# A change to a kernel

A Trainium2 kernel in raw Bass. Each change is traced through the code before it is run; then its result is given, and at the end why.

## The inputs

From the reference program:

~~~python
kernel_name = 'mk_adj_seq_d2_adj_r2_1f9991'
~~~

The reference program's inputs, by name, type and shape:

~~~text
x: float32 [16, 512, 256]
adj: int32 [16, 512, 512]
L0_gnn_Wq: float32 [2, 128, 256]
L0_gnn_bq: float32 [2, 128]
L0_gnn_Wk: float32 [2, 128, 256]
L0_gnn_bk: float32 [2, 128]
L0_gnn_Wc: float32 [2, 256, 256]
L0_gnn_ln_g: float32 [2, 256]
L0_gnn_ln_b: float32 [2, 256]
L1_gnn_Wq: float32 [256, 256]
L1_gnn_bq: float32 [256]
L1_gnn_Wk: float32 [256, 256]
L1_gnn_bk: float32 [256]
L1_gnn_Wv: float32 [256, 256]
L1_gnn_bv: float32 [256]
L1_gnn_Wo: float32 [256, 256]
L1_gnn_bo: float32 [256]
L1_gnn_gamma: float32 [256]
L1_gnn_beta: float32 [256]
~~~

## The kernel

This version passes the check below. Parts that the changes do not touch are left out, as marked.

~~~python
from contextlib import ExitStack
import concourse.bass as bass
from concourse import mybir
P = 128
NB, N, D = 16, 512, 256
F = 128
H, HD = 8, 32
NT = N // P
DC = D // P
LN_EPS = 1e-5
L0_SCALE = float(F) ** -0.5 / 256
L1_SCALE = float(HD) ** -0.5 / 256
MASKED = -1e33
UP = 16.0
NONE_LEFT = 1e28
SUM_FLOOR = 0.5
LOOP_SLOTS = [("H", 3, "i"), ("H", 4, "i"), ("H", 5, "i"), ("L", 0, "i+2"), ("H", 6, "i"), ("H", 7, "i"),
              ("H", 0, "i+1"), ("H", 1, "i+1"), ("H", 2, "i+1"), ("L", 1, "i+2")]
LOOPS = NB - 2
LOOP_TILES = len(LOOP_SLOTS) * NT
TAIL_SLOTS = [("H", h, "i") for h in range(3, 8)] + [("H", h, "i+1") for h in range(8)]
AHEAD = 4
PT_RING = 5
MASKS = 3
SBANKS = 3
LOOP_JOBS = [
# ... lines 27 to 34 left out
    ("V", (0, 2), "i+1", 0, (18, 37)),
    ("QH", (2, 0), "i+1", 1, (19, 21)),
    ("N", None, "i+2", 0, (18,)),
    ("R", None, "i", 1, (22,)),
    ("OG", (1, 2), "i", 1, (22, 24, 26)),
    ("QK", (0, 2), "i+2", 1, (27, 28)),
    ("M", None, "i+3", 0, (29,)),
    ("M", None, "i+3", 1, (32,)),
    ("XW", (1, 0), "i+2", 1, (30, 35)),
    ("WO", (0, 2), "i", 0, (32, 34)),
    ("AV", (1, 2), "i+2", 1, (38, 39, None, None)),
]
PRO_BLOCKS = [
    (3, [("L", 0, 0), ("L", 0, 1)],
# ... lines 49 to 83 left out
TAIL_JOBS = [
# ... lines 85 to 100 left out
PRO_TILES = NT * sum(len(slots) for _, slots, _, _ in PRO_BLOCKS)
PROMPT = {("QK", 1, 0, 0), ("QK", 1, 0, 1), ("W", 0, 1, 0), ("AV", 0, 0, 2), ("AV", 0, 0, 3), ("X", 0, 1, 0),
          ("X", 0, 1, 1), ("QK", 0, 1, 0), ("QK", 0, 1, 1), ("AV", 1, 0, 2), ("AV", 1, 0, 3), ("X", 0, 2, 0),
          ("X", 0, 2, 1), ("QH", 0, 0, 0), ("QH", 0, 0, 1)}
PARTS = {"AV": 4, "OG": 3, "R": 1, "N": 1, "S": 1, "B": 1, "Z": 1, "U": 1, "C": 1, "D": 1, "M": 1}
PRO_SLOTS = sum(len(slots) for _, slots, _, _ in PRO_BLOCKS)
LOOP_COPIES = [(), (3,), (3,), (), (3,), (), (1, 3), (3,), (), ()]
PRO_COPIES, TAIL_COPIES = [(3,)] * (PRO_SLOTS - 3) + [(1, 3)] * 3, [(3,)] * 5 + [(1, 3)] * 8
DVE_COPIES = PRO_COPIES + LOOP_COPIES * LOOPS + TAIL_COPIES
def graph_attention(nc, x, adj, l0, l1, out):
    fp32, fp16, bf16, i32 = mybir.dt.float32, mybir.dt.float16, mybir.dt.bfloat16, mybir.dt.int32
    ALU, ACT = mybir.AluOpType, mybir.ActivationFunctionType
    ALONG = mybir.AxisListType.X
# ... lines 114 to 117 left out
    with ctx:
        def sb(name, shape, dt=fp32):
            return ctx.enter_context(nc.sbuf_tensor(name, shape, dt))
        def sem(name):
            return ctx.enter_context(nc.semaphore(name))
        wq0 = sb("wq0", [P, 2, 2, DC, F], fp16)
        wk0 = sb("wk0", [P, 2, 2, DC, F], fp16)
        wc0 = sb("wc0", [P, 2, 2, DC, D], fp16)
# ... lines 126 to 128 left out
        wo1 = sb("wo1", [P, DC, D])
        wo_h = sb("wo_h", [P, 2, DC, D], fp16)
        bq0 = sb("bq0", [P, 2])
        bk0 = sb("bk0", [P, 2])
        bq1 = sb("bq1", [P, DC])
        bk1 = sb("bk1", [P, DC])
        gain_up = sb("gain_up", [P, 2, DC])
        gain_c = sb("gain_c", [P, 2, DC])
        shift_c = sb("shift_c", [P, 2, DC])
        bx1 = sb("bx1", [P, D], fp16)
        mean_64 = sb("mean_64", [P, P], fp16)
        bv1 = sb("bv1", [P, D])
        bv_wide = sb("bv_wide", [P, DC, P])
        gain = sb("gain", [P, 3, D])
        shift = sb("shift", [P, 3, D])
        ident = sb("ident", [P, P])
        minus_half = sb("minus_half", [P, NT])
        x0 = sb("x0", [P, NT, D])
        x1 = sb("x1", [P, NT, D])
        x2 = sb("x2", [P, NT, D])
        adj_t = sb("adj_t", [P, NT, N], i32)
# ... lines 150 to 157 left out
        y_l = sb("y_l", [P, NT, D])
# ... lines 159 to 164 left out
        ot = sb("ot", [P, 2, N])
        ot_h = sb("ot_h", [P, 2, 2, N], fp16)
        y_f = sb("y_f", [P, NT, D])
        masked_s = sb("masked_s", [P, 4, N])
        probs = sb("probs", [P, 4, N])
        nm_l = sb("nm_l", [P, 2, NT])
        nm_h = sb("nm_h", [P, H, NT])
        sum_l = sb("sum_l", [P, 2, NT, 2])
        sum_h = sb("sum_h", [P, H, NT])
        some_l = sb("some_l", [P, NT])
        r_l = sb("r_l", [P, NT])
        r_h = sb("r_h", [P, 4, NT])
        r_wide = ot[:, 1].rearrange("p (t h d) -> p t h d", t=NT, h=4)
        stats = {s: sb(f"stats_{s}", [P, NT, 6]) for s in "LF"}
        moments = {s: sb(f"moments_{s}", [P, NT, 3]) for s in "LF"}
        minus_mean = {s: sb(f"minus_mean_{s}", [P, NT]) for s in "LF"}
        var_eps = {s: sb(f"var_eps_{s}", [P, NT]) for s in "LF"}
# ... lines 182 to 193 left out
        ps_s = [ctx.enter_context(nc.psum_tensor(f"ps_s{n}", [P, N], fp32)) for n in range(SBANKS)]
        ps_t = [ctx.enter_context(nc.psum_tensor(f"ps_t{n}", [P, NT, P], fp32)) for n in range(2)]
        ps_j = [ctx.enter_context(nc.psum_tensor(f"ps_j{n}", [P, N], fp32)) for n in range(3)]
        bounce = nc.dram_tensor("bounce", [DC, 4, HD, 4, N], fp16).ap()
        weights_in = sem("weights_in")
        ident_zero, ident_in, half_in = sem("ident_zero"), sem("ident_in"), sem("half_in")
        mean_in, bo_added, bx1_hi = sem("mean_in"), sem("bo_added"), sem("bx1_hi")
        pt_lo_ready, xw_hi = sem("pt_lo_ready"), sem("xw_hi")
        x_in, x1_in, adj1_in = sem("x_in"), sem("x1_in"), sem("adj1_in")
        adj_in = [sem(f"adj_in{h}") for h in range(2)]
        mask_ready = sem("mask_ready")
        scores_done, masked, exps = sem("scores_done"), sem("masked"), sem("exps")
        transposed, copied_act, copied_dve = sem("transposed"), sem("copied_act"), sem("copied_dve")
# ... lines 207 to 214 left out
        bias_sums, bias_ready = sem("bias_sums"), sem("bias_ready")
# ... lines 216 to 224 left out
        some_ready, r_l_ready = sem("some_ready"), sem("r_l_ready")
# ... lines 226 to 236 left out
        ln_done = {s: sem(f"ln_done_{s}") for s in "LF"}
        xres_ready, out_stored = sem("xres_ready"), sem("out_stored")
        last_rows, last_stored = sem("last_rows"), sem("last_stored")
        floors_in = sem("floors_in")
        waits_passed = sem("waits_passed")
        FIRST = 2
# ... lines 243 to 245 left out
        N_BIASES_IN = 3
        N_WEIGHTS_IN = 2 + 2 * 3
        def slots_before(i):
            return sum(len(slots) for _, slots, _, _ in PRO_BLOCKS) + len(LOOP_SLOTS) * i
        def nth(b, l):
            if isinstance(b, int) and b + l == 1:
                return 2 if l else 1
            return 2 * b + l
        def l_buffer(b, l):
            return 1 if isinstance(b, int) and (b, l) == (1, 0) else l
        def sums_buffer(b, l):
            return b if early(b, 2) else l
        def y_of(b, l):
            return y_turn if isinstance(b, int) and (b, l) == (1, 0) else y_l
        def q_and_k(b, l):
            if isinstance(b, int) and (b, l) == (1, 0):
                return xt2[:, 0], xt2[:, 1]
            return qt0[:], kt0[:]
        def by_dve(q, r):
            return r in DVE_COPIES[q]
        def copied(q, r):
            mine = [t for t in range(NT) if by_dve(q, t) == by_dve(q, r)]
            by_dve_before = sum(map(len, DVE_COPIES[:q]))
            before = by_dve_before if by_dve(q, r) else NT * q - by_dve_before
            return copied_dve if by_dve(q, r) else copied_act, before + mine.index(r) + 1
        def pt_of(b, n):
            return pt_h[:, (H * b + n) % PT_RING]
        def scores_bank(pos):
            return pos % SBANKS if pos < LOOP_TILES - 1 else 1
        def scores_since(pos):
            return next(d for d in range(1, LOOP_TILES) if scores_bank((pos - d) % LOOP_TILES) == scores_bank(pos))
        def dma_turn(b, l):
            return (None, 1)[b] + l if b < 2 else nth(b, l) - 1
        def wait_xt(eng, b, l):
            if b == 0:
                eng.wait_ge(x_lo, 2 * (l + 1))
            else:
                eng.wait_ge(xt_in, 16 * dma_turn(b, l))
        def wait_xt2(eng, b):
            if b == 0:
                eng.wait_ge(x_lo, 6)
            else:
                eng.wait_ge(xt2_in, 16 * b)
        def x_parts(l, half):
            return [xt2[:, a, half] if l == 2 else xt[:, l_buffer(0, l), a, half] for a in range(2)]
        def x_tile(b):
            return x2 if isinstance(b, int) and b == 1 else x0
        def x_loaded(b):
            if early(b, 2):
                return (x_in, 16) if b == 0 else (x1_in, 16)
            return x_in, 16 * b
        def adj_tile(b, h):
            return (adj_next if b == 1 else adj_t)[:, 2 * h:2 * h + 2]
        def adj_loaded(b, h):
            return (adj1_in, 32) if b == 1 else (adj_in[h], 16 * max(b, 1))
        def in_pairs(b):
            return b < NB - 1
        def early(count, n):
            return isinstance(count, int) and count < n
        def settle(eng):
            eng.sem_inc(waits_passed, 1)
        def program(walk):
            q, last = 0, {}
            for n, (ahead, slots, pre, jobs) in enumerate(PRO_BLOCKS):
                after = ("H", 3, 0) if n == len(PRO_BLOCKS) - 1 else None
                b_ = block(q, slots, pre=pre, jobs=jobs, last=last, after=after, at=q * NT - PRO_TILES, ahead=ahead,
                           prev=PRO_BLOCKS[n - 1][1][-1] if n else None)
                walk(b_)
                q += len(slots)
                last = b_.in_bank
            from_prologue = last
            def named(rows, i):
                graph_of = {"i": i, "i+1": i + 1, "i+2": i + 2, "i+3": i + 3}
                rows = [tuple(graph_of.get(v, v) if isinstance(v, str) else v for v in row) for row in rows]
                return [row for row in rows if NB not in row[2:3]]
            def before_loop_body(i):
                if i == 0:
                    return from_prologue
                return {bank: occupants for bank, occupants in block(0, (), jobs=named(LOOP_JOBS, i - 1)).in_bank.items()}
            for i in range(LOOPS):
                walk(block(slots_before(i), named(LOOP_SLOTS, i), jobs=named(LOOP_JOBS, i),
                           last=before_loop_body(i), before=True, after=("H", 3, i + 1), prev=("L", 1, i + 1)))
            i = LOOPS
            walk(block(slots_before(i), named(TAIL_SLOTS, i), jobs=named(TAIL_JOBS, i),
                       last=before_loop_body(i), before=True, prev=("L", 1, i + 1)))
        class block:
            def __init__(self, q0, slots, pre=(), jobs=(), last=(), before=False, after=None, at=0, ahead=AHEAD, prev=None):
                self.q0, self.slots, self.before, self.after, self.at = q0, slots, before, after, at
                self.n, self.ahead, self.prev = len(slots) * NT, ahead, prev
# ... lines 335 to 345 left out
            def occupy(self, name, banks, b, l, half):
                if banks is None:
                    return ()
                if name == "B":
                    before = sum((self.in_bank.get(bank, ()) for bank in banks), ())
                    self.in_bank.update({bank: ((name, b, l, 0),) for bank in banks})
                    return before
                side = half // 2 if name in ("AV", "OG") else half
                before = self.in_bank.get(banks[side], ())
                self.in_bank[banks[side]] = ((name, b, l, side),)
                return before
            def tile(self, k):
                s, r = k // NT, k % NT
                if s < 0:
                    return None if self.prev is None else (self.q0 + s, r, *self.prev, None)
                pos = (self.at + k) % LOOP_TILES
                if s < len(self.slots):
                    return (self.q0 + s, r, *self.slots[s], pos)
                return None if self.after is None else (self.q0 + s, r, *self.after, pos)
            def tiles_at(self, k, ahead):
                first = not self.before and k == 0
                ks = range(0 if first else k + ahead, k + ahead + 1)
                return [t for t in map(self.tile, ks) if t is not None]
            def slot_of(self, kind, n, b):
                for s, (kind_, n_, b_) in enumerate(self.slots):
                    same_graph = b is b_ or (isinstance(b, int) and isinstance(b_, int) and b == b_)
                    if (kind_, n_) == (kind, n) and same_graph:
                        return self.q0 + s
                return self.q0 - 1
            def late_jobs(self, k):
                def prompt(j):
                    return (j[0], *j[2:5]) in PROMPT
                got = [j for j in self.jobs.get(k - 1, ()) if not prompt(j)]
                return got + [j for j in self.jobs.get(k, ()) if k >= self.n - 1 or prompt(j)]
        PART_PAIRS = ((0, 0), (0, 1), (1, 0))
# ... lines 381 to 392 left out
        def _(sp):
            def load_adj(b, h):
                if not early(b, 2):
                    sp.wait_ge(mask_ready, 2 * (0 if early(b, 3) else b - 1) + h + 1)
                    settle(sp)
                sp.dma_start(adj_tile(b, h), adj_v[b][:, 2 * h:2 * h + 2]).then_inc(adj_loaded(b, h)[0], 16)
            def load_raw(name, src, done_in):
                sp.dma_start(raw[name].rearrange("p (c e) -> p c e", c=DC),
                             src.rearrange("(c p) e -> p c e", p=P)).then_inc(done_in, 16)
            def load_layer(l, done_in):
                for name, src, width in (("wq0", l0["Wq"], F), ("wk0", l0["Wk"], F), ("wc0", l0["Wc"], D)):
                    sp.dma_start(raw[name][:, l * DC * width:(l + 1) * DC * width].rearrange("p (c f) -> p c f", c=DC),
                                 src[l].rearrange("(c p) f -> p c f", p=P)).then_inc(done_in, 16)
            def load_x(b):
                if not early(b, 2):
                    sp.wait_ge(y_ready["L"], 2 * nth(0 if early(b, 3) else b - 1, 0) + 2)
                    settle(sp)
                sp.dma_start(x_tile(b)[:], x_v[b]).then_inc(x_loaded(b)[0], 16)
            def turn_x(b, l):
                L = nth(b, l)
# ... lines 413 to 429 left out
            def turn_x2(b):
                sp.wait_ge(ys_ready, dma_turn(b, 1))
                settle(sp)
                if not early(b, 1):
                    sp.wait_ge(done["V"], 2 * b)
                    settle(sp)
                    sp.wait_ge(done["K"], DC * b)
                    settle(sp)
                sp.dma_start_transpose(xt2[:].rearrange("p a c (t n) -> p (a c t) n", n=P),
                                       ys[:].rearrange("p a c t k -> p (a c t k)")).then_inc(xt2_in, 16)
# ... lines 440 to 459 left out
            for dst, src in ((bq0, l0["bq"]), (bk0, l0["bk"])):
                sp.dma_start(dst[:], src).then_inc(biases0_in, 16)
            load_x(1)
            load_adj(0, 0)
            load_adj(0, 1)
            for dst, src in ((gain_c[:].rearrange("p l c -> p (l c)"), l0["g_c"]),
                             (shift_c[:].rearrange("p l c -> p (l c)"), l0["b_c"])):
                sp.dma_start(dst, src).then_inc(weights1_in, 16)
            load_layer(1, weights1_in)
            for name, src in (("wq1", l1["Wq"]), ("wk1", l1["Wk"]), ("wv1", l1["Wv"])):
                load_raw(name, src, weights1_in)
            turn_x(1, 0)
            for dst, src in ((bq1, l1["bq"]), (bk1, l1["bk"])):
                sp.dma_start(dst[:], src).then_inc(biases_in, 16)
            sp.dma_start(bv1[:], l1["bv"].partition_broadcast(P)).then_inc(biases_in, 16)
            load_adj(1, 0)
# ... lines 476 to 509 left out
            for t in range(NT):
                sp.wait_ge(last_rows, t + 1)
                sp.dma_start(out_v[NB - 1][:, t], y_f[:, t]).then_inc(last_stored, 16)
            sp.wait_ge(last_stored, 16 * NT)
        @blk.gpsimd
        def _(pool):
            pool.memset(ident[:], 1.0).then_inc(ident_zero, 1)
            pool.memset(minus_half[:], -0.5).then_inc(half_in, 1)
            pool.memset(sum_l[:, :, :, 1:2], SUM_FLOOR).then_inc(floors_in, 1)
            for s in "LF":
                pool.memset(moments[s][:, :, 2:3], LN_EPS).then_inc(floors_in, 1)
            pool.memset(mean_64[:], 1.0 / 64).then_inc(mean_in, 1)
            pool.wait_ge(ident_zero, 1)
            pool.affine_select(out=ident[:], in_=ident[:], compare_op=ALU.is_equal, fill=0.0, base=0,
                               pattern=[[-1, P]], channel_multiplier=1).then_inc(ident_in, 1)
            def rstd_of(s, c):
                pool.wait_ge(moments_ready[s], c + 1)
                pool.tensor_tensor(rstd[s][:], var_eps[s][:], minus_half[:], ALU.pow).then_inc(rstd_ready[s], 1)
            def gain_and_shift(s, c, y, norm, dst):
                g = gain[:, norm:norm + 1, :].to_broadcast([P, NT, D])
                h = shift[:, norm:norm + 1, :].to_broadcast([P, NT, D])
                pool.tensor_tensor(dst[:], y[:], g, ALU.mult).then_inc(gained[s], 1)
                pool.wait_ge(gained[s], c + 1)
                if norm == 1 and early(c, 3):
                    pool.wait_ge(shift_ready, 1)
                pool.tensor_tensor(dst[:], dst[:], h, ALU.add).then_inc(ln_done[s], 1)
            def split(src, dst, high, ready, n):
                src = src[:].rearrange("p t (c k) -> p c t k", c=DC)
                pool.tensor_copy(dst[:, 0], src).then_inc(high, 1)
                if ready is not None:
                    pool.wait_ge(high, n + 1)
                    pool.tensor_tensor(dst[:, 1], src, dst[:, 0], ALU.subtract).then_inc(ready, 1)
            def split_x(b):
                pool.wait_ge(*x_loaded(b))
                settle(pool)
                if not early(b, 2):
                    pool.wait_ge(xt_in, 16 * dma_turn(b - 1, 0))
                    settle(pool)
                split(x_tile(b), xs, xs_hi, xs_ready, b - 1)
            def split_y(b, l):
                rstd_of("L", nth(b, l))
                pool.wait_ge(normed["L"], nth(b, l) + 1)
                settle(pool)
                if b == 0:
                    return
                if b > 1:
                    pool.wait_ge(xt2_in, 16 * (b - 1))
                    settle(pool)
                if l == 1:
                    pool.wait_ge(xt_in, 16 * dma_turn(b, 1))
                    settle(pool)
                split(y_of(b, l), ys, ys_hi, ys_ready, dma_turn(b, l) - 1)
            def layer_norm_l0(b, l, dst):
                split_y(b, l)
                gain_and_shift("L", nth(b, l), y_l, l, dst)
            def split_wo():
                pool.tensor_scalar(wo1[:], wo1[:], UP, None, ALU.mult).then_inc(wo_up, 1)
                pool.wait_ge(wo_up, 1)
                pool.tensor_copy(wo_h[:, 0], wo1[:]).then_inc(wo_hi, 1)
                pool.wait_ge(wo_hi, 1)
                pool.tensor_tensor(wo_h[:, 1], wo1[:], wo_h[:, 0], ALU.subtract).then_inc(wo_ready, 1)
            def split_o(b, g):
                pool.wait_ge(ot_ready, FIRST + 2 * b + g + 1)
                settle(pool)
                if not early(b, 1):
                    pool.wait_ge(done["WO"], 2 * b)
                    settle(pool)
                pool.tensor_copy(ot_h[:, 0, g], ot[:, g]).then_inc(ot_hi, 1)
                pool.wait_ge(ot_hi, 2 * b + g + 1)
                pool.tensor_tensor(ot_h[:, 1, g], ot[:, g], ot_h[:, 0, g], ALU.subtract).then_inc(ot_lo, 1)
            def residual(b):
                pool.wait_ge(ln_done["L"], 2 * NB if isinstance(b, int) and b == NB - 1 else 2 * b + 3)
                settle(pool)
                pool.tensor_copy(y_f[:], x2[:]).then_inc(xres_ready, 1)
            def finish(b):
                rstd_of("F", b)
                pool.wait_ge(rstd_ready["F"], b + 1)
                settle(pool)
                for t in range(NT):
                    last = pool.tensor_scalar(y_f[:, t], y_f[:, t], minus_mean["F"][:, t:t + 1],
                                              rstd["F"][:, t:t + 1], ALU.add, ALU.mult)
                last.then_inc(normed["F"], 1)
                pool.wait_ge(normed["F"], b + 1)
                gain_and_shift("F", b, y_f, 2, y_f)
                pool.wait_ge(ln_done["F"], b + 1)
                pool.dma_start(out_v[b], y_f[:]).then_inc(out_stored, 16)
                pool.wait_ge(out_stored, 16 * (b + 1))
            split_x(1)
            pool.wait_ge(weights_in, 16 * N_WEIGHTS_IN)
            split_wo()
            pool.tensor_tensor(shift[:, 1], shift[:, 1], bo1, ALU.add).then_inc(bo_added, 1)
            pool.wait_ge(bo_added, 1)
            layer_norm_l0(0, 0, x1)
            split_y(1, 0)
            split_y(0, 1)
            pool.wait_ge(weights_ready, 3)
            pool.tensor_tensor(y_f[:], y_turn, gain[:, 0:1, :].to_broadcast([P, NT, D]), ALU.mult)\
                .then_inc(gained["L"], 1)
            pool.wait_ge(y_ready["L"], 2 * nth(0, 1) + 2)
            settle(pool)
            pool.wait_ge(gained["L"], nth(1, 0) + 1)
            pool.tensor_tensor(x1[:], y_f[:], shift[:, 0:1, :].to_broadcast([P, NT, D]), ALU.add)\
                .then_inc(ln_done["L"], 1)
            pool.tensor_tensor(x2[:], y_l[:], gain[:, 1:2, :].to_broadcast([P, NT, D]), ALU.mult)\
                .then_inc(gained["L"], 1)
            split_x(2)
            pool.wait_ge(gained["L"], nth(0, 1) + 1)
            pool.wait_ge(shift_ready, 1)
            pool.tensor_tensor(x2[:], x2[:], shift[:, 1:2, :].to_broadcast([P, NT, D]), ALU.add)\
                .then_inc(ln_done["L"], 1)
            for i in range(LOOPS - 1):
                residual(i)
                layer_norm_l0(i + 1, 1, x2)
                split_o(i, 0)
                layer_norm_l0(i + 2, 0, x1)
                split_x(i + 3)
                split_o(i, 1)
                finish(i)
            residual(LOOPS - 1)
            layer_norm_l0(LOOPS, 1, x2)
            split_o(LOOPS - 1, 0)
            layer_norm_l0(LOOPS + 1, 0, x1)
            split_o(LOOPS - 1, 1)
            finish(LOOPS - 1)
            residual(NB - 2)
            layer_norm_l0(NB - 1, 1, x2)
            split_o(NB - 2, 0)
            split_o(NB - 2, 1)
            finish(NB - 2)
            residual(NB - 1)
            rstd_of("F", NB - 1)
        @blk.tensor
        def _(pe):
            def bank(index, occupants):
                for name, b, l, half in occupants:
                    if name == "B":
                        pe.wait_ge(bias_ready, 1)
                    if name == "Z":
                        pe.wait_ge(head_bias_ready, 1)
# ... lines 649 to 669 left out
            def scores(q, r, kind, n, b, pos):
# ... lines 671 to 683 left out
                else:
                    if r == 0 and n % 4 == 0:
                        pe.wait_ge(stacked[n // 4], 16 * 8 * (b + 1))
                    pe.matmul(dst, stack[:, n, 0, r * P:(r + 1) * P], stack[:, n, 1, :],
                              start=True, stop=True).then_inc(scores_done, 1)
            def split_product(dst, lhs, rhs, chunks=DC, more=False):
                terms = [(a, c, e) for e in range(chunks) for a, c in PART_PAIRS]
                for n, (a, c, e) in enumerate(terms):
                    last = pe.matmul(dst, lhs(a, e), rhs(c, e), start=n == 0,
                                     stop=n == len(terms) - 1 and not more)
                return last
            def transposes(q, r, kind, n, b, pos, before_last):
                pe.wait_ge(exps, NT * q + r + 1)
                if before_last is not None and before_last[2] == "L":
                    r_, l, b_ = before_last[1], before_last[3], before_last[4]
                    pe.wait_ge(pt_lo_ready, NT * nth(b_, l) + r_ + 1)
                if not early(NT * q + r, 2):
                    pe.wait_ge(*(copied(q, r - 2) if r >= 2 else copied(q - 1, r + 2)))
                for t in range(NT):
                    last = pe.transpose(ps_t[r % 2][:, t], probs[:, r, t * P:(t + 1) * P], ident[:])
                last.then_inc(transposed, 1)
            def job(name, banks, b, l, half, before, blk_):
                L = nth(b, l)
                def shift_through(sums, n, w, c0, shift_n):
                    for c in range(DC):
                        last = pe.matmul(sums[:, n:n + 1], w(c)[:, c0:c0 + P],
                                         shift_c[:, shift_n, c:c + 1], start=c == 0, stop=c == DC - 1)
                    return last
# ... lines 712 to 766 left out
                if name == "AV":
# ... lines 768 to 773 left out
                    last = split_product(out_bank[:, at:at + D], lambda a, t: pt_l[:, a, t, r * P:(r + 1) * P],
                                         lambda a, t: xw[:, a, t], NT)
                    last.then_inc(done["AV"], 1)
                if name == "XW":
                    wait_xt(pe, b, l)
                    out_bank = bank(banks[half], before)
                    if early(L, 1):
                        pe.wait_ge(weights0_ready, 3)
                    if early(b, 1) and l == 1:
                        pe.wait_ge(bias_ready, 1)
                        pe.wait_ge(weights_ready, 2)
                    for t in range(2):
                        at = (2 * half + t) * P
                        last = split_product(out_bank[:, t * D:(t + 1) * D], lambda a, c: xt[:, l_buffer(b, l), a, c, at:at + P],
                                             lambda a, c: wc0[:, a, l, c], more=l == 1)
                        if l == 1:
                            last = pe.matmul(out_bank[:, t * D:(t + 1) * D], mean_64[:], bx1[:],
                                             start=False, stop=True)
                    last.then_inc(done["XW"], 1)
                if name == "QH":
                    wait_xt2(pe, b)
                    if early(b, 1) and half == 0:
                        pe.wait_ge(weights_in, 16 * N_WEIGHTS_IN)
                        pe.wait_ge(weights_ready, 3)
                    out_bank = bank(banks[half], before)
                    w = (wq1, wk1)[half]
                    last = split_product(out_bank[:], lambda a, c: w[:, a, c, l * P:(l + 1) * P],
# ... lines 801 to 850 left out
            def walk(b_):
                for j in b_.pre:
                    job(*j, b_)
                for k in range(b_.n):
# ... lines 855 to 859 left out
                    transposes(*b_.tile(k), b_.tile(k - 2))
                    for t in ahead:
                        scores(*t)
                    for j in b_.jobs.get(k, ()):
                        job(*j, b_)
            pe.sem_inc(done["RB"], FIRST)
            pe.wait_ge(ident_in, 1)
            pe.wait_ge(mean_in, 1)
            program(walk)
        @blk.scalar
        def _(act):
            def exp(q, r, kind, n, b, pos):
                tile = NT * q + r
                act.wait_ge(masked, tile + 1)
                if not early(tile, 4):
                    act.wait_ge(transposed, tile - 3)
                nm, total = (nm_l, sum_l[:, :, :, 0]) if kind == "L" else (nm_h, sum_h)
                n = sums_buffer(b, n) if kind == "L" else n
                act.activation(probs[:, r], masked_s[:, r], ACT.Exp, bias=nm[:, n, r:r + 1], scale=-1.0,
                               accum_out=total[:, n, r:r + 1]).then_inc(exps, 1)
            def copy_tile(q, r, kind, n, b, pos):
                act.wait_ge(transposed, NT * q + r + 1)
                dst = (pt_l[:, 0] if kind == "L" else pt_of(b, n))[:, :, r * P:(r + 1) * P]
                act.activation(dst, ps_t[r % 2][:], ACT.Copy).then_inc(copied_act, 1)
            def job(name, banks, b, l, half, before, blk_):
                L = nth(b, l)
                if name == "S":
                    act.wait_ge(weights0_in, 16 * N_WEIGHTS0_IN)
                    for full, part, _ in split_weights[0]:
                        act.activation(part(0), full, ACT.Copy, scale=UP).then_inc(weights_hi, 1)
                    act.wait_ge(bias0_ready, 1)
                if name == "W" and half == 0:
                    act.wait_ge(scaled, 1)
                    for full, part, width in split_weights[l]:
                        for c in range(DC):
                            at = slice(c * width, (c + 1) * width)
                            act.activation(part(0)[:, at], full[:, at], ACT.Copy, scale=gain_up[:, l - 1, c:c + 1])\
                                .then_inc(weights_hi, 1)
                if name == "R":
                    act.wait_ge(r_h_ready, 2 * b + l + 1)
                    act.wait_ge(done["RB"], FIRST + 2 * b + l)
                    act.activation(r_wide.rearrange("p t h d -> p h t d"),
                                   r_h[:].unsqueeze(3).to_broadcast([P, 4, NT, HD]), ACT.Copy)\
                        .then_inc(r_wide_ready, 1)
                if banks is None or name in "BCZU":
                    return
                bank = ps_j[banks[half % 2]][:]
                if name == "X":
                    act.wait_ge(x_turned, 2 * l + half + 1)
                    act.activation(x_parts(l, half)[0], bank, ACT.Copy).then_inc(x_hi, 1)
                if name == "QK":
                    act.wait_ge(done["QK"], 2 * L + half + 1)
                    dst, bias = q_and_k(b, l)[half], (bq0, bk0)[half]
                    if early(b, 1) and l == 1:
                        act.wait_ge(bias_ready, 1)
                    act.activation(dst[:, 0], bank, ACT.Identity, bias=bias[:, l:l + 1]).then_inc(qk_hi, 1)
                if name == "XW":
                    act.wait_ge(done["XW"], 2 * L + half + 1)
                    act.activation(xw[:, 0, 2 * half:2 * half + 2].rearrange("p t e -> p (t e)"), bank, ACT.Copy,
                                   scale=1 / UP)\
                        .then_inc(xw_hi, 1)
                if name == "V":
                    act.wait_ge(done["V"], 2 * b + half + 1)
                    act.activation(v1[:, b % 2, 2 * half:2 * half + 2].rearrange("p t d -> p (t d)"), bank, ACT.Copy,
                                   scale=1 / UP).then_inc(v_ready, 1)
                if name == "QH":
                    act.wait_ge(done["QK"[half]], DC * b + l + 1)
                    if not early(b, 1):
                        act.wait_ge(bounced[half][l], 16 * b)
                    bias = (bq1, bk1)[half]
                    if early(b, 1):
                        act.wait_ge(head_bias_ready, 1)
                    act.activation(parts[:, l, 2 * half], bank, ACT.Identity, bias=bias[:, l:l + 1])\
                        .then_inc(hi_ready["QK"[half]], 1)
                if name == "OG" and half == 2:
                    g = l
                    act.wait_ge(done["RB"], FIRST + 2 * b + g + 1)
                    act.wait_ge(ot_ready, FIRST + 2 * b + g)
                    act.activation(rb[:], ps_j[banks[1]][:], ACT.Copy).then_inc(rb_ready, 1)
            def walk(b_):
                for j in b_.pre:
                    job(*j, b_)
                for k in range(b_.n):
                    for t in b_.tiles_at(k, b_.ahead - 2):
                        exp(*t)
                    copy_now(b_, k)
                    for j in b_.late_jobs(k):
                        job(*j, b_)
            def copy_now(b_, k):
                t = b_.tile(k)
                if not by_dve(*t[:2]):
                    copy_tile(*t)
# ... lines 952 to 954 left out
        def _(dve):
# ... lines 956 to 971 left out
            def copy_tile(q, r, kind, n, b, pos):
                dve.wait_ge(transposed, NT * q + r + 1)
                dst = (pt_l[:, 0] if kind == "L" else pt_of(b, n))[:, :, r * P:(r + 1) * P]
                dve.tensor_copy(dst, ps_t[r % 2][:]).then_inc(copied_dve, 1)
            def low_tile(q, r, kind, n, b, pos):
                dve.wait_ge(transposed, NT * q + r + 1)
                dve.wait_ge(*copied(q, r))
                at = slice(r * P, (r + 1) * P)
                low_part(pt_l[:, 1, :, at], ps_t[r % 2][:], pt_l[:, 0, :, at], pt_lo_ready)
            def statistics(s, c, y, half):
# ... lines 982 to 985 left out
                if half == 1:
# ... lines 987 to 993 left out
                    dve.tensor_reduce(var_eps[s][:], moments[s][:, :, 1:3], ALONG, ALU.add)\
                        .then_inc(moments_ready[s], 1)
            def low_part(dst, full, high, ready):
                dve.tensor_tensor(dst, full, high, ALU.subtract).then_inc(ready, 1)
            def low_weights(n, which=range(3)):
                for m, (full, part, width) in enumerate(split_weights[n]):
# ... lines 1000 to 1013 left out
            def make_mask(b, h):
                dve.wait_ge(*adj_loaded(b, h))
                settle(dve)
                dve.tensor_scalar(masks[b % MASKS][:, 2 * h:2 * h + 2], adj_tile(b, h), 0.0, MASKED, ALU.is_equal,
                                  ALU.mult).then_inc(mask_ready, 1)
            def job(name, banks, b, l, half, before, blk_):
                L = nth(b, l)
                if name == "S":
                    low_weights(0)
                    dve.wait_ge(biases0_in, 16 * N_BIASES0_IN)
                    dve.tensor_scalar(bq0[:, 0:1], bq0[:, 0:1], UP, None, ALU.mult)
                    dve.tensor_scalar(bk0[:, 0:1], bk0[:, 0:1], UP, None, ALU.mult).then_inc(bias0_ready, 1)
                    make_mask(0, 0)
                    make_mask(0, 1)
                if name == "D":
                    dve.wait_ge(weights1_in, 16 * N_WEIGHTS1_IN)
                    dve.tensor_scalar(gain_up[:], gain_c[:], UP, None, ALU.mult).then_inc(scaled, 1)
                    dve.tensor_copy(shift_wide, shift_c[:].unsqueeze(3).to_broadcast([P, 2, DC, P]))\
                        .then_inc(wide_ready, 1)
                if name == "B":
                    dve.wait_ge(bias_sums, 1)
                    wide = ps_j[banks[0]][:]
                    sums = wide[:, D:]
                    dve.tensor_tensor(bq0[:, 1:2], bq0[:, 1:2], sums[:, 0:1], ALU.add)
                    dve.tensor_tensor(bk0[:, 1:2], bk0[:, 1:2], sums[:, 1:2], ALU.add).then_inc(bias_added, 1)
                    dve.wait_ge(bias_added, 1)
                    for bias in (bq0[:, 1:2], bk0[:, 1:2]):
                        dve.tensor_scalar(bias, bias, UP, None, ALU.mult)
                    dve.tensor_scalar(bx1[:], wide[:, 0:D], UP, None, ALU.mult).then_inc(bx1_hi, 1)
                    dve.wait_ge(bx1_hi, 1)
                    lower = slice(P // 2, P)
                    dve.scalar_tensor_tensor(bx1[lower], wide[lower, 0:D], UP, bx1[lower], ALU.mult, ALU.subtract)\
                        .then_inc(bias_ready, 1)
                if name == "Z":
                    dve.wait_ge(biases_in, 16 * N_BIASES_IN)
                    dve.wait_ge(head_sums, 1)
                    sums = ps_j[banks[0]]
                    dve.tensor_tensor(bq1[:], bq1[:], sums[:, 0:2], ALU.add)
                    dve.tensor_tensor(bk1[:], bk1[:], sums[:, 2:4], ALU.add).then_inc(head_added, 1)
                    dve.wait_ge(head_added, 1)
                    dve.tensor_scalar(bq1[:], bq1[:], UP, None, ALU.mult)
                    dve.tensor_scalar(bk1[:], bk1[:], UP, None, ALU.mult).then_inc(head_bias_ready, 1)
                if name == "U":
                    dve.wait_ge(bv_sums, 1)
                    dve.tensor_copy(bv_wide[:], ps_j[banks[0]][:, 0:2].unsqueeze(2).to_broadcast([P, DC, P])).then_inc(bv_ready, 1)
                if name == "C":
                    dve.wait_ge(bv_through, 1)
                    dve.wait_ge(bo_added, 1)
                    dve.scalar_tensor_tensor(shift[:, 1], ps_j[banks[0]][:, 0:D], 1 / UP, shift[:, 1], ALU.mult,
                                             ALU.add).then_inc(shift_ready, 1)
                if name == "W" and half:
                    dve.wait_ge(scaled, 1)
# ... lines 1066 to 1074 left out
                        last = dve.tensor_scalar(y[:, t], y[:, t], minus_mean["L"][:, t:t + 1],
                                                 rstd["L"][:, t:t + 1], ALU.add, ALU.mult)
                    last.then_inc(normed["L"], 1)
                    return
                if name == "R":
                    g = l
                    G = 2 * b + g
# ... lines 1082 to 1092 left out
                if name == "QK":
                    dve.wait_ge(qk_hi, 2 * L + half + 1)
                    dst, bias = q_and_k(b, l)[half], (bq0, bk0)[half]
                    dve.scalar_tensor_tensor(dst[:, 1], bank, bias[:, l:l + 1], dst[:, 0],
                                             ALU.add, ALU.subtract).then_inc(qk_ready, 1)
                if name == "XW":
                    dve.wait_ge(xw_hi, 2 * L + half + 1)
                    dve.scalar_tensor_tensor(xw[:, 1, nts], two, 1 / UP, xw[:, 0, nts], ALU.mult,
                                             ALU.subtract).then_inc(xw_ready, 1)
                if name == "AV" and half % 2 == 1:
                    if half == 1:
                        dve.wait_ge(done["AV"], NT * L + 2)
                        dve.wait_ge(exps, NT * (blk_.slot_of("L", l, b) + 1))
                        if early(L, 1):
                            dve.wait_ge(floors_in, 3)
                        dve.tensor_reduce(some_l[:], sum_l[:, sums_buffer(b, l)], ALONG, ALU.max).then_inc(some_ready, 1)
                        dve.wait_ge(some_ready, L + 1)
                        dve.reciprocal(r_l[:], some_l[:]).then_inc(r_l_ready, 1)
                        dve.wait_ge(r_l_ready, L + 1)
                        if (b, l) == (1, 0):
                            dve.wait_ge(bo_added, 1)
                        elif not early(L, 1):
                            dve.wait_ge(gained["L"], 1 if (b, l) == (0, 1) else L)
                        if l == 0:
                            dve.wait_ge(*x_loaded(b))
                        else:
                            dve.wait_ge(ln_done["L"], nth(b, 0) + 1)
                    dve.wait_ge(done["AV"], NT * L + half + 1)
                    src = x1 if l else x_tile(b)
# ... lines 1122 to 1134 left out
                if name == "OG" and half == 2:
                    g = l
                    dve.wait_ge(done["O"], 2 * (2 * b + g + 1))
                    dve.wait_ge(rb_ready, FIRST + 2 * b + g + 1)
                    dve.tensor_tensor(ot[:, g], ps_j[banks[0]][:], rb[:], ALU.mult).then_inc(ot_ready, 1)
                if name == "WO":
                    dve.wait_ge(done["WO"], 2 * b + half + 1)
                    dve.wait_ge(xres_ready, b + 1)
                    dve.scalar_tensor_tensor(y_f[:, nts], two, 1 / UP, y_f[:, nts], ALU.mult,
                                             ALU.add).then_inc(y_ready["F"], 1)
                    statistics("F", b, y_f, half)
            def walk(b_):
                for j in b_.pre:
                    job(*j, b_)
                for k in range(b_.n):
                    for t in b_.tiles_at(k, b_.ahead - 1):
                        mask(*t)
                    t = b_.tile(k)
# ... lines 1153 to 1163 left out
            for t in range(NT):
                dve.scalar_tensor_tensor(y_f[:, t], y_f[:, t], minus_mean["F"][:, t:t + 1], gain[:, 2],
                                         ALU.add, ALU.mult).then_inc(normed["F"], 1)
            dve.wait_ge(rstd_ready["F"], NB)
            for t in range(NT):
                dve.wait_ge(normed["F"], NB - 1 + t + 1)
                dve.scalar_tensor_tensor(y_f[:, t], y_f[:, t], rstd["F"][:, t:t + 1], shift[:, 2],
                                         ALU.mult, ALU.add).then_inc(last_rows, 1)
def kernel(**inputs):
    import numpy as _np
# ... lines 1174 to 1178 left out
    def dram(name, a):
        a = _np.ascontiguousarray(a)
        arrays[name] = a
        return nc.dram_tensor(name, a.shape, _mybir.dt.from_np(a.dtype), kind="ExternalInput").ap()
    def arr(name):
        return _np.asarray(inputs[name])
# ... lines 1185 to 1209 left out
    out = nc.dram_tensor("out_dram", arrays["x_dram"].shape, _mybir.dt.float32, kind="ExternalOutput").ap()
# ... lines 1211 to 1214 left out
~~~

## The check

Each version is built for the chip and then run in the instruction-level simulator with its race detector on. The run must end, and the outputs must be finite and agree with the reference within bounds. A version can fail by a data race, a semaphore race, a deadlock, NaN or inf, wrong values, a read of memory that it has not written, or a refusal by the build. The simulator fills memory that was never written with NaN and refuses most reads of bytes that still belong to an earlier tile.

## Change 1, to the kernel above

~~~diff
--- before.py
+++ after.py
@@ -38,8 +38,8 @@
     ("R", None, "i", 1, (22,)),
     ("OG", (1, 2), "i", 1, (22, 24, 26)),
     ("QK", (0, 2), "i+2", 1, (27, 28)),
-    ("M", None, "i+3", 0, (29,)),
-    ("M", None, "i+3", 1, (32,)),
+    ("M", None, "i+3", 0, (33,)),
+    ("M", None, "i+3", 1, (34,)),
     ("XW", (1, 0), "i+2", 1, (30, 35)),
     ("WO", (0, 2), "i", 0, (32, 34)),
     ("AV", (1, 2), "i+2", 1, (38, 39, None, None)),
@@ -135,8 +135,7 @@
         gain_up = sb("gain_up", [P, 2, DC])
         gain_c = sb("gain_c", [P, 2, DC])
         shift_c = sb("shift_c", [P, 2, DC])
-        bx1 = sb("bx1", [P, D], fp16)
-        mean_64 = sb("mean_64", [P, P], fp16)
+        bx1 = sb("bx1", [P, D])
         bv1 = sb("bv1", [P, D])
         bv_wide = sb("bv_wide", [P, DC, P])
         gain = sb("gain", [P, 3, D])
@@ -169,9 +168,10 @@
         probs = sb("probs", [P, 4, N])
         nm_l = sb("nm_l", [P, 2, NT])
         nm_h = sb("nm_h", [P, H, NT])
-        sum_l = sb("sum_l", [P, 2, NT, 2])
+        sum_l = sb("sum_l", [P, 2, NT, 3])
         sum_h = sb("sum_h", [P, H, NT])
         some_l = sb("some_l", [P, NT])
+        has_l = sb("has_l", [P, 2, NT])
         r_l = sb("r_l", [P, NT])
         r_h = sb("r_h", [P, 4, NT])
         r_wide = ot[:, 1].rearrange("p (t h d) -> p t h d", t=NT, h=4)
@@ -197,7 +197,7 @@
         bounce = nc.dram_tensor("bounce", [DC, 4, HD, 4, N], fp16).ap()
         weights_in = sem("weights_in")
         ident_zero, ident_in, half_in = sem("ident_zero"), sem("ident_in"), sem("half_in")
-        mean_in, bo_added, bx1_hi = sem("mean_in"), sem("bo_added"), sem("bx1_hi")
+        bo_added, shifted = sem("bo_added"), sem("shifted")
         pt_lo_ready, xw_hi = sem("pt_lo_ready"), sem("xw_hi")
         x_in, x1_in, adj1_in = sem("x_in"), sem("x1_in"), sem("adj1_in")
         adj_in = [sem(f"adj_in{h}") for h in range(2)]
@@ -516,9 +516,9 @@
             pool.memset(ident[:], 1.0).then_inc(ident_zero, 1)
             pool.memset(minus_half[:], -0.5).then_inc(half_in, 1)
             pool.memset(sum_l[:, :, :, 1:2], SUM_FLOOR).then_inc(floors_in, 1)
+            pool.memset(sum_l[:, :, :, 2:3], 1.0).then_inc(floors_in, 1)
             for s in "LF":
                 pool.memset(moments[s][:, :, 2:3], LN_EPS).then_inc(floors_in, 1)
-            pool.memset(mean_64[:], 1.0 / 64).then_inc(mean_in, 1)
             pool.wait_ge(ident_zero, 1)
             pool.affine_select(out=ident[:], in_=ident[:], compare_op=ALU.is_equal, fill=0.0, base=0,
                                pattern=[[-1, P]], channel_multiplier=1).then_inc(ident_in, 1)
@@ -532,7 +532,7 @@
                 pool.wait_ge(gained[s], c + 1)
                 if norm == 1 and early(c, 3):
                     pool.wait_ge(shift_ready, 1)
-                pool.tensor_tensor(dst[:], dst[:], h, ALU.add).then_inc(ln_done[s], 1)
+                pool.tensor_tensor(dst[:], dst[:], h, ALU.add).then_inc(shifted if norm == 0 else ln_done[s], 1)
             def split(src, dst, high, ready, n):
                 src = src[:].rearrange("p t (c k) -> p c t k", c=DC)
                 pool.tensor_copy(dst[:, 0], src).then_inc(high, 1)
@@ -559,6 +559,15 @@
                     pool.wait_ge(xt_in, 16 * dma_turn(b, 1))
                     settle(pool)
                 split(y_of(b, l), ys, ys_hi, ys_ready, dma_turn(b, l) - 1)
+            def add_bx(b, dst):
+                if early(b, 1):
+                    pool.wait_ge(bias_ready, 1)
+                    settle(pool)
+                pool.wait_ge(shifted, b + 1)
+                for t in range(NT):
+                    last = pool.scalar_tensor_tensor(dst[:, t], bx1[:], has_l[:, b % 2, t:t + 1], dst[:, t],
+                                                     ALU.mult, ALU.add)
+                last.then_inc(ln_done["L"], 1)
             def layer_norm_l0(b, l, dst):
                 split_y(b, l)
                 gain_and_shift("L", nth(b, l), y_l, l, dst)
@@ -600,6 +609,7 @@
             pool.tensor_tensor(shift[:, 1], shift[:, 1], bo1, ALU.add).then_inc(bo_added, 1)
             pool.wait_ge(bo_added, 1)
             layer_norm_l0(0, 0, x1)
+            add_bx(0, x1)
             split_y(1, 0)
             split_y(0, 1)
             pool.wait_ge(weights_ready, 3)
@@ -609,7 +619,8 @@
             settle(pool)
             pool.wait_ge(gained["L"], nth(1, 0) + 1)
             pool.tensor_tensor(x1[:], y_f[:], shift[:, 0:1, :].to_broadcast([P, NT, D]), ALU.add)\
-                .then_inc(ln_done["L"], 1)
+                .then_inc(shifted, 1)
+            add_bx(1, x1)
             pool.tensor_tensor(x2[:], y_l[:], gain[:, 1:2, :].to_broadcast([P, NT, D]), ALU.mult)\
                 .then_inc(gained["L"], 1)
             split_x(2)
@@ -622,14 +633,16 @@
                 layer_norm_l0(i + 1, 1, x2)
                 split_o(i, 0)
                 layer_norm_l0(i + 2, 0, x1)
+                split_o(i, 1)
                 split_x(i + 3)
-                split_o(i, 1)
+                add_bx(i + 2, x1)
                 finish(i)
             residual(LOOPS - 1)
             layer_norm_l0(LOOPS, 1, x2)
             split_o(LOOPS - 1, 0)
             layer_norm_l0(LOOPS + 1, 0, x1)
             split_o(LOOPS - 1, 1)
+            add_bx(LOOPS + 1, x1)
             finish(LOOPS - 1)
             residual(NB - 2)
             layer_norm_l0(NB - 1, 1, x2)
@@ -780,15 +793,11 @@
                     if early(L, 1):
                         pe.wait_ge(weights0_ready, 3)
                     if early(b, 1) and l == 1:
-                        pe.wait_ge(bias_ready, 1)
                         pe.wait_ge(weights_ready, 2)
                     for t in range(2):
                         at = (2 * half + t) * P
                         last = split_product(out_bank[:, t * D:(t + 1) * D], lambda a, c: xt[:, l_buffer(b, l), a, c, at:at + P],
-                                             lambda a, c: wc0[:, a, l, c], more=l == 1)
-                        if l == 1:
-                            last = pe.matmul(out_bank[:, t * D:(t + 1) * D], mean_64[:], bx1[:],
-                                             start=False, stop=True)
+                                             lambda a, c: wc0[:, a, l, c])
                     last.then_inc(done["XW"], 1)
                 if name == "QH":
                     wait_xt2(pe, b)
@@ -864,7 +873,6 @@
                         job(*j, b_)
             pe.sem_inc(done["RB"], FIRST)
             pe.wait_ge(ident_in, 1)
-            pe.wait_ge(mean_in, 1)
             program(walk)
         @blk.scalar
         def _(act):
@@ -1039,11 +1047,7 @@
                     dve.wait_ge(bias_added, 1)
                     for bias in (bq0[:, 1:2], bk0[:, 1:2]):
                         dve.tensor_scalar(bias, bias, UP, None, ALU.mult)
-                    dve.tensor_scalar(bx1[:], wide[:, 0:D], UP, None, ALU.mult).then_inc(bx1_hi, 1)
-                    dve.wait_ge(bx1_hi, 1)
-                    lower = slice(P // 2, P)
-                    dve.scalar_tensor_tensor(bx1[lower], wide[lower, 0:D], UP, bx1[lower], ALU.mult, ALU.subtract)\
-                        .then_inc(bias_ready, 1)
+                    dve.tensor_copy(bx1[:], wide[:, 0:D]).then_inc(bias_ready, 1)
                 if name == "Z":
                     dve.wait_ge(biases_in, 16 * N_BIASES_IN)
                     dve.wait_ge(head_sums, 1)
@@ -1104,8 +1108,10 @@
                         dve.wait_ge(done["AV"], NT * L + 2)
                         dve.wait_ge(exps, NT * (blk_.slot_of("L", l, b) + 1))
                         if early(L, 1):
-                            dve.wait_ge(floors_in, 3)
-                        dve.tensor_reduce(some_l[:], sum_l[:, sums_buffer(b, l)], ALONG, ALU.max).then_inc(some_ready, 1)
+                            dve.wait_ge(floors_in, 4)
+                        if l == 0:
+                            dve.tensor_reduce(has_l[:, b % 2], sum_l[:, sums_buffer(b, l), :, 0:3:2], ALONG, ALU.min)
+                        dve.tensor_reduce(some_l[:], sum_l[:, sums_buffer(b, l), :, 0:2], ALONG, ALU.max).then_inc(some_ready, 1)
                         dve.wait_ge(some_ready, L + 1)
                         dve.reciprocal(r_l[:], some_l[:]).then_inc(r_l_ready, 1)
                         dve.wait_ge(r_l_ready, L + 1)
~~~

### Trace

1. Hunks in order.
- LOOP_JOBS: the two "M" rows move from 29 and 32 to 33 and 34.
- `bx1` becomes fp32 and `mean_64` goes. `sum_l` gets a third column, and `has_l` [P, 2, NT] is new.
- Semaphores: `mean_in` and `bx1_hi` go, `shifted` comes.
- Pool: a memset of `sum_l[..., 2:3]` to 1.0 is added and the `mean_64` memset goes. `gain_and_shift` raises `shifted` when `norm == 0`. `add_bx` is new, with four call sites. `split_o(i, 1)` moves before `split_x(i + 3)`.
- PE: "XW" drops its bias matmul and its `bias_ready` wait, and the start drops `mean_in`.
- DVE: "B" writes `bx1` by one copy. "AV" waits `floors_in` 4, adds a min reduce into `has_l`, and slices the max reduce to `0:2`.

2. Arithmetic. Before, two fp16 halves of `UP * wide` were averaged into XW and scaled by `1 / UP`, so every xw row gained the bias b. After AV and the reciprocal of max(sum, 0.5), each row gained b·sum/max(sum, 0.5). Now x1 gains `bx1 * has_l`, with has = min(sum, 1). A row with neighbours has a largest exponential of about 1, so sum is at least about 1 and both forms give b. A row with none has sum 0, and both give 0. Layer 0's sums serve layer 1 because `masks[b % MASKS]` belongs to the graph. The printed "AV" reads `src = x1 if l`, so the residual carries the term. `ys` for layer 1 is split from `y_of`, not from x1, so nothing is counted twice.

3. The reduces. `sum_l[:, buf, :, 0:3:2]` is [P, 4, 2]: columns 0 (sum) and 2 (1.0). The max reads columns 0 and 1. Pool raises `floors_in` for two column memsets and two epsilon memsets, four in all, and the wait is 4. Column 0 is covered by the `exps` wait. No unwritten byte is read.

4. Is x1's count still right? `ln_done["L"]` is raised once per normalisation: (0,0) at 1 and (1,0) at 2, both by `add_bx`; (0,1) at 3; (1,1) at 4; (2,0) at 5 by `add_bx(2, x1)`. DVE for l = 1 waits `nth(b, 0) + 1`: 1, 2, 5, and 31 for graph 15. Each is met only once the bias has been added. `residual(i)` waits 2i+3: 3, then 5, which `add_bx(2)` has raised before `finish(0)`. The last waits are 29, 31, 32. `shifted` counts 1, 2, 3, … against `b + 1`.

5. Inside `add_bx`: `shifted` closes the read-after-write on Pool. The four tile instructions touch disjoint columns, and the final increment sits on the last of a strict FIFO queue, whose core shares complete in order.

6. Is `has_l` visible to Pool? DVE writes it with no increment, then runs the max reduce with `some_ready`, the AV work, the statistics and the normalisation. Pool's `moments_ready` and `normed` waits both follow it on DVE's FIFO. Overwriting: slot 0 for graph 2 is written at AV(2,0), after DVE passed AV(0,1)'s `ln_done` wait of 1, which follows `add_bx(0)`. For graph b, AV(b-2,1) half 1 has passed by the same token: in the loop it belongs to an earlier iteration. The slot is free.

7. Operand legality. `scalar_tensor_tensor` on Pool takes bx1[:] [P, 256], a [P, 1] scalar and dst[:, t] [P, 256], all fp32 in SBUF; no PSUM is involved. The argument order agrees with the DVE uses. The Trainium skill does not say whether Pool carries this form; no printed line refuses it. DVE's copy takes one PSUM input.

8. Removed waits. `bias_ready` on PE guarded bx1 and now has no such reader; `bank` still waits it for a "B" occupant, and wc0's layer-1 parts keep `weights_ready` 2. ACT's QK(0,1) keeps its own `bias_ready` wait. `mean_in` guarded only mean_64 on the printed lines. `bias_ready` still follows the in-place bq0/bk0 scalings on DVE's queue.

9. Does the new Pool wait on `bias_ready`, before `split_y(1, 0)`, close a cycle? DVE's "B" must run before DVE's QK(0,1), since that waits `qk_hi`, which ACT raises after `bias_ready`. Pool work behind the wait starts with `add_bx(0)`'s own four tile instructions, whose `ln_done` DVE's AV(0,1) waits for, and goes on with rstd for (1,0), needed by DVE's N(1,0), which follows AV(1,0). PRO_BLOCKS is partly left out, so the positions are not fully visible; PROMPT names QK(0,1) before AV(1,0), which agrees with B coming first. `scaled` needs `weights1_in`, whose loads SP issues before `turn_x(1, 0)`. No printed dependency of B reaches Pool's later work.

10. Pool's reorder. `add_bx(i+2)` now sits behind `split_x(i+3)`, which needs `x_loaded(i+3)`. In the passing order `split_x(i+3)` preceded `split_o(i, 1)`, which feeds WO at 32, so that load could already finish by then; AV's `ln_done` wait comes at 39. `split_o(i, 1)` needs OG's product at 26, and the delayed `xs` serves transfer 2(i+3)-1, after transfer 2(i+2) for (i+2,1) used at 27. So SP's earlier turn does not wait on it. `finish(i)` needs WO at 34, before 39.

11. M at 33 and 34. It overwrites `masks[i % 3]`; graph i's last use is H 7, tiles 20 to 23, masked no later than k = 20 on the same engine. First use of graph i+3 is L 0 in the next iteration, tile 12. SP's `load_adj` waits the same order of counts. SP's loop lines are left out; should `load_x(i+3)` stand behind that load, `split_o` no longer waits for it and 34 still precedes 39.

12. Space: bx1 +512 bytes, mean_64 −256, `sum_l` +32, `has_l` +32, a growth of 320 bytes per partition. The total cannot be formed from the printed lines.

13. Weighing: no fault found on printed lines. The riskiest new access is Pool's read of `bx1` and `has_l` in `add_bx`, closed by `pool.wait_ge(bias_ready, 1)` and by the `normed` wait. The residual doubt is a cycle in the unseen prologue and SP order, or a refusal of the Pool instruction. The forecast is a pass.

Verdict before the run: it passes the check (chance of passing: 83 in 100).

### Result

The version was refused by the build.

~~~text
ValueError: I-1327: Engine Pool is invalid for TensorScalarPtr instruction. Must be DVE. A scalar_tensor_tensor runs only on the Vector engine (DVE), and the compiler refuses the program. Use nc.vector.scalar_tensor_tensor
  line 1217, in kernel: graph_attention(nc, x, adj, l0, l1, out)
  line 514, in graph_attention: @blk.gpsimd
  line 612, in _: add_bx(0, x1)
  line 568, in add_bx: last = pool.scalar_tensor_tensor(dst[:, t], bx1[:], has_l[:, b % 2, t:t + 1], dst[:, t],
~~~

## Trying a fix

The message refuses `pool.scalar_tensor_tensor`: a TensorScalarPtr instruction of that form may run only on DVE. Its traceback goes from `add_bx(0, x1)`, line 612, to line 568, so the change's new function `add_bx` set it off at its first call, while the kernel was being built. Step 7 of the trace let that operand form pass because no printed line refused it. The three later calls of `add_bx` share the line, and every other `scalar_tensor_tensor` on the printed lines is issued by `dve`. A repair can form `bx1 * has_l` and add it to x1 with instructions that Pool already issues here, which needs a place for the product. Moving the add to DVE could reorder the increments of `ln_done["L"]` that `residual` counts, so the mend stays in `add_bx`.

~~~diff
--- before.py
+++ after.py
@@ -137,4 +137,5 @@
         shift_c = sb("shift_c", [P, 2, DC])
         bx1 = sb("bx1", [P, D])
+        bx_row = sb("bx_row", [P, D])
         bv1 = sb("bv1", [P, D])
         bv_wide = sb("bv_wide", [P, DC, P])
@@ -198,5 +199,5 @@
         weights_in = sem("weights_in")
         ident_zero, ident_in, half_in = sem("ident_zero"), sem("ident_in"), sem("half_in")
-        bo_added, shifted = sem("bo_added"), sem("shifted")
+        bo_added, shifted, bx_steps = sem("bo_added"), sem("shifted"), sem("bx_steps")
         pt_lo_ready, xw_hi = sem("pt_lo_ready"), sem("xw_hi")
         x_in, x1_in, adj1_in = sem("x_in"), sem("x1_in"), sem("adj1_in")
@@ -566,7 +567,12 @@
                 pool.wait_ge(shifted, b + 1)
                 for t in range(NT):
-                    last = pool.scalar_tensor_tensor(dst[:, t], bx1[:], has_l[:, b % 2, t:t + 1], dst[:, t],
-                                                     ALU.mult, ALU.add)
-                last.then_inc(ln_done["L"], 1)
+                    step = (2 * NT - 1) * b + 2 * t
+                    if t > 0:
+                        pool.wait_ge(bx_steps, step)
+                    pool.tensor_scalar(bx_row[:], bx1[:], has_l[:, b % 2, t:t + 1], None, ALU.mult)\
+                        .then_inc(bx_steps, 1)
+                    pool.wait_ge(bx_steps, step + 1)
+                    pool.tensor_tensor(dst[:, t], dst[:, t], bx_row[:], ALU.add)\
+                        .then_inc(ln_done["L"] if t == NT - 1 else bx_steps, 1)
             def layer_norm_l0(b, l, dst):
                 split_y(b, l)
~~~

Both new instructions are of kinds that Pool already issues, and each product and each reuse of `bx_row` is behind a wait. `bx_steps` rises by seven per graph, four products and three adds; the fourth add raises `ln_done["L"]`, so its counts stand. Between graphs, DVE's or Pool's `ln_done` wait orders the reuse. `bx_row` adds 1024 bytes per partition to an unknown total, and the refusal may have hidden a race or a deadlock. A pass is likelier. Chance of passing: 77 in 100.

The patched version passed the check.

The pass confirms that the split form builds and that its waits and counts satisfy the race detector; the patched version was not run on a chip. The patch cures the fault and keeps the whole change. It gives up 1024 bytes per partition for `bx_row` and the overlap of the four tiles, since each product now waits for the previous add. No run tested whether those reuse waits are needed. Nor did a run test the statement that moving the add to DVE could reorder the increments of `ln_done["L"]`; that would depend on where the add and its waits were placed.

## Why change 1 failed

The rule that decides the case comes from the build message: a `scalar_tensor_tensor` runs only on the Vector engine. It concerns the engine and the instruction form, whatever the operands, counts or schedule. Before the change the kernel kept to it, because on the printed lines DVE alone issued that form and Pool's program had no such call. Separate permitted instructions, with a wait between them, form the same product and sum on Pool, and that version passed the check.

On a chip. The build refuses this version, so no program exists and nothing reaches a chip.

The trace in hindsight. Step 7 went wrong. It checked dtype, memory, shapes and argument order, then let the absence of a refusing line stand in for a rule. It also compared the call with "the DVE uses", which show only that the Vector engine carries the form.

The printed code gave a warning. Pool's arithmetic in the passing kernel uses `tensor_tensor`, `tensor_scalar` and `tensor_copy`, and `finish` performs its add and multiply by `pool.tensor_scalar` with two [P, 1] scalars. That pattern suggests the limit without proving it; the engine rule itself comes from the message.

Step 13 named "a refusal of the Pool instruction" as a residual doubt, yet ranked the reads of `bx1` and `has_l` as riskiest. Step 6 holds: the patched version keeps the `has_l` write without an increment and the same Pool waits on `moments_ready` and `normed`, and it passed with the race detector on.

To carry over. When a change places an instruction on an engine where the kernel has not used it, check that the engine accepts that instruction form before checking operands and waits. A `scalar_tensor_tensor` on Pool is refused; the patched version uses `tensor_scalar` followed by `tensor_tensor`, with a wait between them.
